# Rescheduling the PE, ScalarE and VectorE work slots within a batch of the hand-synchronised graph-attention kernel

A Trainium2 kernel in raw Bass, reviewed for correctness before it was run.

## The reference

~~~python
import numpy as np
import jax
import jax.numpy as jnp
def _softmax(x, axis=-1):
    return jax.nn.softmax(x, axis=axis)
def _gelu(x):
    return jax.nn.gelu(x, approximate=True)
def _silu(x):
    return jax.nn.silu(x)
def _sigmoid(x):
    return jax.nn.sigmoid(x)
def _layernorm(x, axis=-1, eps=1e-05):
    m = jnp.mean(x, axis=axis, keepdims=True)
    v = jnp.var(x, axis=axis, keepdims=True)
    return (x - m) / jnp.sqrt(v + eps)
def _scatter_add(tgt, idx, src, axis=0):
    return tgt.at[idx].add(src)
def _segment_sum(src, seg, n):
    return jax.ops.segment_sum(src, seg, n)
kernel_name = 'mk_adj_resnorm_d1_adj_r2_34e60a'
def setup_inputs(seed: int=0):
    np.random.seed(seed)
    _w = jnp.asarray
    def _rec_inputs():
        import jax
        import jax.numpy as jnp
        _gk = jax.random.key(seed)
        x = -0.0002928 + 1 * jax.random.normal(jax.random.fold_in(_gk, 1), (16, 512, 256), jnp.float32)
        _a = jax.random.bernoulli(jax.random.fold_in(_gk, 2), 0.00390625, (16, 512, 512))
        _a = jnp.logical_or(_a, jnp.swapaxes(_a, -1, -2))
        _a = jnp.logical_or(_a, jnp.eye(512, dtype=bool))
        adj = _a.astype(jnp.int32)
        return (x, adj)
    x, adj = _rec_inputs()
    def _L0_gnn_setup():
        import jax, jax.numpy as jnp
        import numpy as np
        B, N, D = (8, 512, 256)
        NH = 8
        DK = D // NH
        key = jax.random.key(seed)
        ks = jax.random.split(key, 6)
        x = jax.random.normal(ks[0], (B, N, D), dtype=jnp.float32)
        adj = jax.random.randint(ks[1], (B, N, N), 0, 2, dtype=jnp.int32)
        adj = jnp.maximum(adj, jnp.eye(N, dtype=jnp.int32)[None])
        s = 1.0 / np.sqrt(D)
        Wq = jax.random.normal(ks[2], (D, D), dtype=jnp.float32) * s
        Wk = jax.random.normal(ks[3], (D, D), dtype=jnp.float32) * s
        Wv = jax.random.normal(ks[4], (D, D), dtype=jnp.float32) * s
        Wo = jax.random.normal(ks[5], (D, D), dtype=jnp.float32) * s
        return {'x': x, 'adj': adj, 'Wq': Wq, 'Wk': Wk, 'Wv': Wv, 'Wo': Wo}
    _L0_gnn_all = _L0_gnn_setup()
    _L0_gnn_in = {k: v for k, v in _L0_gnn_all.items() if k in ('Wq', 'Wk', 'Wv', 'Wo')}
    del _L0_gnn_all
    return {'x': x, 'adj': adj, 'L0_gnn_Wq': _L0_gnn_in['Wq'], 'L0_gnn_Wk': _L0_gnn_in['Wk'], 'L0_gnn_Wv': _L0_gnn_in['Wv'], 'L0_gnn_Wo': _L0_gnn_in['Wo']}
def reference(x, adj, L0_gnn_Wq, L0_gnn_Wk, L0_gnn_Wv, L0_gnn_Wo):
    import jax
    import jax.numpy as jnp
    def _L0_gnn_ref(x, adj, Wq, Wk, Wv, Wo):
        import jax, jax.numpy as jnp
        import numpy as np
        B, N, D = (8, 512, 256)
        NH = 8
        DK = D // NH
        b, n, d = x.shape
        sqrt_dk = jnp.asarray(np.sqrt(DK), dtype=x.dtype)
        def heads(t):
            return t.reshape(b, n, NH, DK).transpose(0, 2, 1, 3)
        q = heads(x @ Wq)
        k = heads(x @ Wk)
        v = heads(x @ Wv)
        scores = jnp.einsum('bhnd,bhmd->bhnm', q, k) / sqrt_dk
        mask = adj.astype(bool)[:, None]
        scores = jnp.where(mask, scores, -jnp.inf)
        attn = jax.nn.softmax(scores, axis=-1)
        out = jnp.einsum('bhnm,bhmd->bhnd', attn, v)
        out = out.transpose(0, 2, 1, 3).reshape(b, n, d)
        return jax.nn.relu(out) @ Wo
    x = _layernorm(x + _L0_gnn_ref(x, adj, L0_gnn_Wq, L0_gnn_Wk, L0_gnn_Wv, L0_gnn_Wo), axis=-1)
    return x
_drawn_inputs = setup_inputs
def setup_inputs(seed=0):
    import zlib
    import numpy as np
    out = dict(_drawn_inputs(seed))
    spreads = {}
    factors = {}
    for name, (base, spread) in spreads.items():
        noise = np.random.default_rng([zlib.crc32(name.encode()), seed]).standard_normal(out[name].shape)
        drawn = base * np.exp(spread * noise) if base else spread * noise
        out[name] = jnp.asarray(drawn.astype(out[name].dtype))
    for name, factor in factors.items():
        out[name] = (out[name] * factor).astype(out[name].dtype)
    return out
~~~

## The kernel before

This version passed the check below.

~~~python
from contextlib import ExitStack
import numpy as np
import concourse.bass as bass
from concourse import mybir
F32 = mybir.dt.float32
F32R = mybir.dt.float32r
BF16 = mybir.dt.bfloat16
I32 = mybir.dt.int32
ALU = mybir.AluOpType
ACT = mybir.ActivationFunctionType
P = 128
NEG_EDGE = 1.0e30
EPS = 1e-5
def build(nc, x, adj, wq, wk, wv, wo, out):
    B, N, D = x.shape
    NH, DK = 8, D // 8
    NT = N // P
    DT = D // P
    HG = P // DK
    NG = NH // HG
    GS = NT * HG
    STEPS = NG * GS
    AHEAD = 3
    SCALE = -1.0 / float(np.sqrt(DK))
    assert (NT, DT, HG, NG) == (4, 2, 4, 2)
    x_d = x.rearrange("b (t p) d -> b p t d", p=P)
    adj_d = adj.rearrange("b (t p) m -> b p t m", p=P)
    out_d = out.rearrange("b (t p) d -> b p t d", p=P)
    with ExitStack() as ctx:
        def sb(name, shape, dt=F32):
            return ctx.enter_context(nc.sbuf_tensor(name, shape, dt))
        def sem(name):
            return ctx.enter_context(nc.semaphore(name))
        def psum(name, shape):
            return ctx.enter_context(nc.psum_tensor(name, shape, F32))
        ident = sb("ident", [P, P])
        w_in = sb("w_in", [P, 4, DT, D])
        w_hi = sb("w_hi", [P, 4, DT, D], F32R)
        w_lo = sb("w_lo", [P, 4, DT, D], F32R)
        x_in = sb("x_in", [P, NT, D])
        x_res = sb("x_res", [P, NT, D])
        adj_in = sb("adj_in", [P, NT, N], I32)
        mask = sb("mask", [P, NT, N], BF16)
        xt_hi = sb("xt_hi", [P, DT, N], F32R)
        xt_lo = sb("xt_lo", [P, DT, N], F32R)
        qk_parts = sb("qk_parts", [P, 4, N], F32R)
        HIGH, LOW = (1, 2), (0, 3)
        stacks = sb("stacks", [3 * DK, 2, NH, N], F32R)
        v_sb = sb("v_sb", [P, NT, D])
        masked_sc = sb("masked_sc", [P, 4, N])
        row_min = sb("row_min", [P, STEPS])
        probs = sb("probs", [P, 4, N])
        den = sb("den", [P, NG, GS])
        rden = sb("rden", [P, NG, GS])
        rden_x = sb("rden_x", [P, NG, GS, DK])
        rden_t = sb("rden_t", [P, N])
        probs_t = [sb(f"probs_t{g}", [P, HG, NT, N]) for g in range(NG)]
        relu_t = sb("relu_t", [P, NG, N])
        relu_hi = sb("relu_hi", [P, NG, N], F32R)
        relu_lo = sb("relu_lo", [P, NG, N], F32R)
        z = sb("z", [P, NT, D])
        stats = sb("stats", [P, NT, 6])
        mean_var = sb("mean_var", [P, NT, 2])
        var_eps = sb("var_eps", [P, NT])
        rstd = sb("rstd", [P, NT])
        minus_half = sb("minus_half", [P, NT])
        out_sb = sb("out_sb", [P, NT, D])
        sc_ps = psum("sc_ps", [P, 2, N])
        tr_ps = psum("tr_ps", [P, 2, N])
        av_ps = psum("av_ps", [P, NG, N])
        work_ps = psum("work_ps", [P, 2, N])
        s_const = sem("s_const")
        s_w = sem("s_w")
        s_whi = sem("s_whi")
        s_wlo = sem("s_wlo")
        s_x = sem("s_x")
        s_xres = sem("s_xres")
        s_adj = sem("s_adj")
        s_mask = sem("s_mask")
        s_stack = [sem(f"s_stack{h}") for h in range(HG)]
        s_scored = sem("s_scored")
        s_masked = sem("s_masked")
        s_exped = sem("s_exped")
        s_turned = sem("s_turned")
        s_copied_a = sem("s_copied_a")
        s_copied_v = sem("s_copied_v")
        s_av = sem("s_av")
        s_recip = sem("s_recip")
        s_rdx = sem("s_rdx")
        s_rd = sem("s_rd")
        s_rdc = sem("s_rdc")
        s_relu = sem("s_relu")
        s_rhi = sem("s_rhi")
        s_rlo = sem("s_rlo")
        s_xt = sem("s_xt")
        s_xhi = sem("s_xhi")
        s_xlo = sem("s_xlo")
        s_qk = sem("s_qk")
        s_qkhi = sem("s_qkhi")
        s_qklo = sem("s_qklo")
        s_v = sem("s_v")
        s_vc = sem("s_vc")
        s_y = sem("s_y")
        s_z = sem("s_z")
        s_stats = sem("s_stats")
        s_aggr = sem("s_aggr")
        s_ve = sem("s_ve")
        s_rstd = sem("s_rstd")
        s_norm = sem("s_norm")
        s_out = sem("s_out")
        STACKED = 3 * 16
        block = ctx.enter_context(nc.Block())
        def over_batches(eng, batch):
            batch(0, True, False)
            batch(1, False, False)
            with eng.Fori(2, B - 1) as b:
                batch(b, False, False)
            batch(B - 1, False, True)
        def start_met(instruction):
            return instruction.wait_op(s_const, 1, "sem-ge")
        @block.sync
        def _(sp):
            def load_x(b):
                sp.dma_start(x_in[:], x_d[b]).then_inc(s_x, 16)
            def load_adj(b):
                sp.dma_start(adj_in[:], adj_d[b]).then_inc(s_adj, 16)
            def stack(g):
                pairs = (slice(1, 3), slice(1, 4, 2), slice(0, 3, 2))
                for h in range(HG):
                    for r, parts in enumerate(pairs):
                        sp.dma_start(stacks[r * DK:(r + 1) * DK, :, HG * g + h, :].bitcast(F32),
                                     qk_parts[h * DK:(h + 1) * DK, parts, :].bitcast(F32)
                                     ).then_inc(s_stack[h], 16)
            def stack_g0(b):
                sp.wait_ge(s_qklo, 4 * b + 2)
                stack(0)
            load_x(0)
            for i, w in enumerate((wq, wk, wv, wo)):
                sp.dma_start(w_in[:, i], w.rearrange("(c p) n -> p c n", p=P)).then_inc(s_w, 16)
            load_adj(0)
            stack_g0(0)
            def batch(b, first, last):
                if not last:
                    sp.wait_ge(s_xt, 2 * b + 2)
                    load_x(b + 1)
                    sp.wait_ge(s_mask, NT * b + NT)
                    load_adj(b + 1)
                sp.wait_ge(s_qklo, 4 * b + 4)
                stack(1)
                if not first:
                    sp.wait_ge(s_z, 2 * (b - 1))
                    sp.dma_start(x_res[:], x_d[b - 1]).then_inc(s_xres, 16)
                if not last:
                    stack_g0(b + 1)
                if not first:
                    sp.wait_ge(s_norm, NT * b)
                    sp.dma_start(out_d[b - 1], out_sb[:]).then_inc(s_out, 16)
            over_batches(sp, batch)
            sp.wait_ge(s_z, 2 * (B - 1))
            sp.dma_start(x_res[:], x_d[B - 1]).then_inc(s_xres, 16)
            sp.wait_ge(s_norm, NT * B)
            sp.dma_start(out_d[B - 1], out_sb[:]).then_inc(s_out, 16)
            sp.wait_ge(s_out, 16 * B)
        @block.tensor
        def _(pe):
            def scores(b, s):
                g, t, h = s // GS, s % GS // HG, s % HG
                if t == 0:
                    pe.wait_ge(s_stack[h], STACKED * (2 * b + g + 1))
                if not (isinstance(b, int) and b == 0 and s < 2):
                    pe.wait_ge(s_masked, STEPS * b + s - 1)
                pe.matmul(sc_ps[:, s % 2, :], stacks[:, 0, HG * g + h, t * P:(t + 1) * P],
                          stacks[:, 1, HG * g + h, :], start=True, stop=True).then_inc(s_scored, 1)
            def turn(b, s):
                if not (isinstance(b, int) and b == 0 and s < 2):
                    pe.wait_ge(s_copied_a if s % 2 == 0 else s_copied_v, STEPS // 2 * b + s // 2)
                pe.wait_ge(s_exped, STEPS * b + s + 1)
                for m in range(NT):
                    last = pe.transpose(tr_ps[:, s % 2, m * P:(m + 1) * P],
                                        probs[:, s % 4, m * P:(m + 1) * P], ident[:])
                last.then_inc(s_turned, 1)
            def turn_x(b, c):
                if c == 0:
                    pe.wait_ge(s_x, 16 * (b + 1))
                for t in range(NT):
                    last = pe.transpose(work_ps[:, 1 - c, t * P:(t + 1) * P],
                                        x_in[:, t, c * P:(c + 1) * P], ident[:])
                last.then_inc(s_xt, 1)
            def project_qk(which, g, bank, c):
                for n, (wp, xp) in enumerate(((w_hi, xt_hi), (w_hi, xt_lo), (w_lo, xt_hi))):
                    last = pe.matmul(work_ps[:, bank, :], wp[:, which, c, g * P:(g + 1) * P], xp[:, c, :],
                                     start=(c == 0 and n == 0), stop=(c == DT - 1 and n == 2))
                if c == DT - 1:
                    last.then_inc(s_qk, 1)
            def project_v(half, bank, i):
                t = 2 * half + i
                n = 0
                for c in range(DT):
                    for xp, wp in ((xt_hi, w_hi), (xt_lo, w_hi), (xt_hi, w_lo)):
                        last = pe.matmul(work_ps[:, bank, i * D:(i + 1) * D], xp[:, c, t * P:(t + 1) * P],
                                         wp[:, 2, c, :], start=(n == 0), stop=(n == 3 * DT - 1))
                        n += 1
                if i == 1:
                    last.then_inc(s_v, 1)
            def turn_rden(g, bank):
                for t in range(NT):
                    r = rden_x[:, g, t * HG:(t + 1) * HG, :].rearrange("p h d -> p (h d)")
                    last = pe.transpose(work_ps[:, bank, t * P:(t + 1) * P], r, ident[:])
                last.then_inc(s_rd, 1)
            def attend(g, m):
                for h in range(HG):
                    c0 = (HG * g + h) * DK
                    last = pe.matmul(av_ps[h * DK:(h + 1) * DK, g, :], v_sb[:, m, c0:c0 + DK],
                                     probs_t[g][:, h, m, :], start=(m == 0), stop=(m == NT - 1))
                if m == NT - 1:
                    last.then_inc(s_av, 1)
            def project_out(t):
                i, n = t % 2, 0
                for g in range(NG):
                    for rp, wp in ((relu_hi, w_hi), (relu_hi, w_lo), (relu_lo, w_hi)):
                        last = pe.matmul(av_ps[:, t // 2, i * D:(i + 1) * D], rp[:, g, t * P:(t + 1) * P],
                                         wp[:, 3, g, :], start=(n == 0), stop=(n == 3 * NG - 1))
                        n += 1
                if i == 1:
                    last.then_inc(s_y, 1)
            def all_copied(b):
                pe.wait_ge(s_copied_a, STEPS // 2 * b)
                pe.wait_ge(s_copied_v, STEPS // 2 * b)
            pe.wait_ge(s_const, 2)
            turn_x(0, 0)
            turn_x(0, 1)
            pe.wait_ge(s_wlo, 4)
            pe.wait_ge(s_xhi, 2)
            pe.wait_ge(s_xlo, 2)
            for c in range(DT):
                project_qk(0, 0, 1, c)
            for c in range(DT):
                project_qk(1, 0, 0, c)
            for s in range(AHEAD):
                scores(0, s)
            def batch(b, first, last):
                for s in range(STEPS):
                    ahead = s + AHEAD
                    if ahead < STEPS:
                        scores(b, ahead)
                    elif not last:
                        scores(b + 1, ahead - STEPS)
                    turn(b, s)
                    if s == 0:
                        if first:
                            pe.wait_ge(s_qklo, 2)
                        else:
                            pe.wait_ge(s_rdc, 2 * b - 1)
                        project_qk(0, 1, 0, 0)
                    if s == 1:
                        project_qk(0, 1, 0, 1)
                    if s == 2:
                        project_qk(1, 1, 1, 0)
                    if s == 3:
                        project_qk(1, 1, 1, 1)
                    if s in (4, 5, 6, 8) and not first:
                        if s == 4:
                            all_copied(b)
                            pe.wait_ge(s_z, 2 * b - 2)
                        attend(1, (4, 5, 6, 8).index(s))
                    if s == 7 and not first:
                        pe.wait_ge(s_rdx, 2 * b)
                        pe.wait_ge(s_qklo, 4 * b + 3)
                        turn_rden(1, 0)
                    if s == 9:
                        pe.wait_ge(s_qklo, 4 * b + 4)
                        project_v(0, 1, 0)
                    if s == 10:
                        project_v(0, 1, 1)
                    if s == 11:
                        if first:
                            pe.wait_ge(s_qklo, 3)
                        else:
                            pe.wait_ge(s_rdc, 2 * b)
                        project_v(1, 0, 0)
                    if s == 12:
                        project_v(1, 0, 1)
                    if s == 13 and not last:
                        pe.wait_ge(s_vc, 2 * b + 1)
                        turn_x(b + 1, 0)
                    if s == 14 and not last:
                        pe.wait_ge(s_vc, 2 * b + 2)
                        turn_x(b + 1, 1)
                    if s == 15 and not first:
                        pe.wait_ge(s_rlo, 2 * b)
                        project_out(0)
                    if s == 16 and not first:
                        project_out(1)
                    if s == 17 and not last:
                        pe.wait_ge(s_xhi, 2 * b + 4)
                        pe.wait_ge(s_xlo, 2 * b + 4)
                        project_qk(0, 0, 1, 0)
                    if s == 18 and not last:
                        project_qk(0, 0, 1, 1)
                    if s == 19 and not last:
                        project_qk(1, 0, 0, 0)
                    if s == 20 and not last:
                        project_qk(1, 0, 0, 1)
                    if s in (22, 24, 26, 28):
                        if s == 22:
                            pe.wait_ge(s_copied_a, STEPS // 2 * b + GS // 2)
                            pe.wait_ge(s_copied_v, STEPS // 2 * b + GS // 2)
                            pe.wait_ge(s_vc, 2 * b + 2)
                            if not first:
                                pe.wait_ge(s_z, 2 * b - 1)
                        attend(0, (s - 22) // 2)
                    if s == 21:
                        pe.wait_ge(s_rdx, 2 * b + 1)
                        if not last:
                            pe.wait_ge(s_qklo, 4 * b + 5)
                        turn_rden(0, 1)
                    if s == 23 and not first:
                        project_out(2)
                    if s == 25 and not first:
                        project_out(3)
            over_batches(pe, batch)
            all_copied(B)
            pe.wait_ge(s_z, 2 * (B - 1))
            for m in range(NT):
                attend(1, m)
            pe.wait_ge(s_rdx, 2 * B)
            turn_rden(1, 0)
            pe.wait_ge(s_rlo, 2 * B)
            for t in range(NT):
                project_out(t)
        @block.scalar
        def _(act):
            def exp(b, s, first):
                g = s // GS
                if not first and s % GS == 0:
                    act.wait_ge(s_recip, 2 * b - 1 + g)
                if not (first and s < 4):
                    act.wait_ge(s_turned, STEPS * b + s - 3)
                act.wait_ge(s_masked, STEPS * b + s + 1)
                act.activation(probs[:, s % 4, :], masked_sc[:, s % 4, :], ACT.Exp,
                               bias=row_min[:, s:s + 1], scale=-1.0,
                               accum_out=den[:, g, s % GS:s % GS + 1]).then_inc(s_exped, 1)
            def copy_turned(b, s, first):
                g, t, h = s // GS, s % GS // HG, s % HG
                if s % GS == 0 and not first:
                    act.wait_ge(s_av, 2 * b - 1 + g)
                act.wait_ge(s_turned, STEPS * b + s + 1)
                act.copy(probs_t[g][:, h, :, t * P:(t + 1) * P],
                         tr_ps[:, s % 2, :].rearrange("p (m n) -> p m n", m=NT)).then_inc(s_copied_a, 1)
            def high_x(b, c):
                act.wait_ge(s_xt, 2 * b + c + 1)
                act.copy(xt_hi[:, c, :], work_ps[:, 1 - c, :]).then_inc(s_xhi, 1)
            def high_qk(b, which, g, bank):
                act.wait_ge(s_qk, 4 * b + 2 * g + which + 1)
                act.copy(qk_parts[:, HIGH[which], :], work_ps[:, bank, :]).then_inc(s_qkhi, 1)
            def copy_v(b, half, bank, first):
                if not first:
                    act.wait_ge(s_av, 2 * b)
                act.wait_ge(s_v, 2 * b + half + 1)
                act.copy(v_sb[:, 2 * half:2 * half + 2, :].rearrange("p t d -> p (t d)"),
                         work_ps[:, bank, :]).then_inc(s_vc, 1)
            def copy_rden(n, bank):
                act.wait_ge(s_relu, n)
                act.wait_ge(s_rd, n + 1)
                act.copy(rden_t[:], work_ps[:, bank, :]).then_inc(s_rdc, 1)
            high_x(0, 0)
            high_x(0, 1)
            high_qk(0, 0, 0, 1)
            high_qk(0, 1, 0, 0)
            def batch(b, first, last):
                for s in range(STEPS):
                    exp(b, s, first)
                    if s == 0 and not first:
                        copy_turned(b - 1, STEPS - 2, False)
                    if s % 2 == 0 and s >= 2:
                        copy_turned(b, s - 2, first)
                    if s == 4:
                        high_qk(b, 0, 1, 0)
                    if s == 6:
                        high_qk(b, 1, 1, 1)
                    if s == 10 and not first:
                        copy_rden(2 * b - 1, 0)
                    if s == 12:
                        copy_v(b, 0, 1, first)
                    if s == 14:
                        copy_v(b, 1, 0, first)
                    if s == 15 and not last:
                        high_x(b + 1, 0)
                    if s == 16 and not last:
                        high_x(b + 1, 1)
                    if s == 20 and not last:
                        high_qk(b + 1, 0, 0, 1)
                    if s == 22 and not last:
                        high_qk(b + 1, 1, 0, 0)
                    if s == 24:
                        copy_rden(2 * b, 1)
            over_batches(act, batch)
            copy_turned(B - 1, STEPS - 2, False)
            copy_rden(2 * B - 1, 0)
        @block.vector
        def _(dve):
            def mask_and_min(b, s, first):
                g, t = s // GS, s % GS // HG
                if g == 0 and s % HG == 0:
                    dve.wait_ge(s_mask, NT * b + t + 1)
                if not (first and s < 4):
                    dve.wait_ge(s_exped, STEPS * b + s - 3)
                dve.wait_ge(s_scored, STEPS * b + s + 1)
                start_met(dve.tensor_tensor_reduce(
                    masked_sc[:, s % 4, :], sc_ps[:, s % 2, :], mask[:, t, :], 1.0, 3.0e38,
                    ALU.add, ALU.min, row_min[:, s:s + 1])).then_inc(s_masked, 1)
            def copy_turned(b, s, first):
                g, t, h = s // GS, s % GS // HG, s % HG
                if s % GS == 1 and not first:
                    dve.wait_ge(s_av, 2 * b - 1 + g)
                dve.wait_ge(s_turned, STEPS * b + s + 1)
                dve.tensor_copy(probs_t[g][:, h, :, t * P:(t + 1) * P],
                                tr_ps[:, s % 2, :].rearrange("p (m n) -> p m n", m=NT)).then_inc(s_copied_v, 1)
            def low_x(b, c):
                dve.wait_ge(s_xhi, 2 * b + c + 1)
                dve.tensor_tensor(xt_lo[:, c, :], work_ps[:, 1 - c, :],
                                  xt_hi[:, c, :].bitcast(F32), ALU.subtract).then_inc(s_xlo, 1)
            def low_qk(b, which, g, bank):
                dve.wait_ge(s_qkhi, 4 * b + 2 * g + which + 1)
                dve.tensor_tensor(qk_parts[:, LOW[which], :], work_ps[:, bank, :],
                                  qk_parts[:, HIGH[which], :].bitcast(F32), ALU.subtract).then_inc(s_qklo, 1)
            def invert(b, g, first):
                if not first:
                    dve.wait_ge(s_rdx, 2 * b - 1 + g)
                dve.wait_ge(s_exped, STEPS * b + GS * (g + 1))
                dve.reciprocal(rden[:, g, :], den[:, g, :]).then_inc(s_recip, 1)
            def relu(b, g, first):
                dve.wait_ge(s_rdc, 2 * b + g + 1)
                dve.wait_ge(s_av, 2 * b + g + 1)
                if not first:
                    dve.wait_ge(s_rlo, 2 * b - 1 + g)
                dve.scalar_tensor_tensor(out=relu_t[:, g, :], in0=av_ps[:, g, :], scalar=0.0, in1=rden_t[:],
                                         op0=ALU.max, op1=ALU.mult).then_inc(s_relu, 1)
            def add_residual(b, half):
                two = slice(2 * half, 2 * half + 2)
                if half == 0:
                    dve.wait_ge(s_xres, 16 * (b + 1))
                    dve.wait_ge(s_norm, NT * b)
                dve.wait_ge(s_y, 2 * b + half + 1)
                dve.tensor_tensor(z[:, two, :], av_ps[:, half, :].rearrange("p (t d) -> p t d", t=2),
                                  x_res[:, two, :], ALU.add).then_inc(s_z, 1)
            def node_stats(b, t):
                dve.wait_ge(s_z, 2 * b + t // 2 + 1)
                dve.bn_stats(stats[:, t, :], z[:, t, :]).then_inc(s_stats, 1)
            def node_mean_var(b):
                for t in range(NT):
                    dve.wait_ge(s_stats, NT * b + t + 1)
                    start_met(dve.bn_aggr(mean_var[:, t, :], stats[:, t, :])).then_inc(s_aggr, 1)
            dve.wait_ge(s_w, 4 * 16)
            for i, c in enumerate((SCALE, 1.0, 1.0, 1.0)):
                dve.tensor_scalar(w_hi[:, i], w_in[:, i], c, None, ALU.mult).then_inc(s_whi, 1)
            for i, c in enumerate((SCALE, 1.0, 1.0, 1.0)):
                dve.wait_ge(s_whi, i + 1)
                dve.scalar_tensor_tensor(out=w_lo[:, i], in0=w_in[:, i], scalar=c,
                                         in1=w_hi[:, i].bitcast(F32), op0=ALU.mult,
                                         op1=ALU.subtract).then_inc(s_wlo, 1)
            low_x(0, 0)
            low_x(0, 1)
            low_qk(0, 0, 0, 1)
            low_qk(0, 1, 0, 0)
            def batch(b, first, last):
                for s in range(STEPS):
                    mask_and_min(b, s, first)
                    if s in (0, 2) and not first:
                        copy_turned(b - 1, STEPS - 3 + s, False)
                    if s % 2 == 0 and s >= 4:
                        copy_turned(b, s - 3, first)
                    if s == 1 and not first:
                        invert(b - 1, 1, False)
                    if s == 5:
                        low_qk(b, 0, 1, 0)
                    if s == 7:
                        low_qk(b, 1, 1, 1)
                    if s == 12 and not first:
                        relu(b - 1, 1, False)
                    if s == 17:
                        invert(b, 0, first)
                        if not last:
                            low_x(b + 1, 0)
                    if s == 18 and not last:
                        low_x(b + 1, 1)
                    if s == 20 and not first:
                        add_residual(b - 1, 0)
                    if s == 21 and not last:
                        low_qk(b + 1, 0, 0, 1)
                    if s == 23 and not last:
                        low_qk(b + 1, 1, 0, 0)
                    if s in (25, 26) and not first:
                        node_stats(b - 1, s - 25)
                    if s == 28 and not first:
                        add_residual(b - 1, 1)
                    if s in (29, 30) and not first:
                        node_stats(b - 1, s - 27)
                    if s == 31:
                        if not first:
                            node_mean_var(b - 1)
                        relu(b, 0, first)
            over_batches(dve, batch)
            for s in (STEPS - 3, STEPS - 1):
                copy_turned(B - 1, s, False)
            invert(B - 1, 1, False)
            relu(B - 1, 1, False)
            for half in range(2):
                add_residual(B - 1, half)
            for t in range(NT):
                node_stats(B - 1, t)
            node_mean_var(B - 1)
        @block.gpsimd
        def _(pool):
            pool.memset(ident[:], 0.0).then_inc(s_const, 1)
            pool.wait_ge(s_const, 1)
            pool.affine_select(out=ident[:], in_=ident[:], compare_op=ALU.not_equal, fill=1.0, base=0,
                               pattern=[[-1, P]], channel_multiplier=1).then_inc(s_const, 1)
            pool.memset(minus_half[:], -0.5).then_inc(s_const, 1)
            def make_mask(b, t, first):
                if t == 0:
                    pool.wait_ge(s_adj, 16 * (b + 1))
                if not first:
                    pool.wait_ge(s_masked, STEPS * (b - 1) + GS + HG * (t + 1))
                start_met(pool.tensor_scalar(mask[:, t, :], adj_in[:, t, :], 0.0, NEG_EDGE, ALU.is_equal,
                                             ALU.mult)).then_inc(s_mask, 1)
            def spread_rden(b, g, first):
                if not first:
                    pool.wait_ge(s_rd, 2 * b - 1 + g)
                pool.wait_ge(s_recip, 2 * b + g + 1)
                start_met(pool.tensor_copy(rden_x[:, g], rden[:, g, :].unsqueeze(2).broadcast_to([P, GS, DK]))
                          ).then_inc(s_rdx, 1)
            def split_relu(b, g, first):
                if not first:
                    pool.wait_ge(s_y, 2 * b)
                pool.wait_ge(s_relu, 2 * b + g + 1)
                start_met(pool.tensor_copy(relu_hi[:, g, :], relu_t[:, g, :])).then_inc(s_rhi, 1)
                pool.wait_ge(s_rhi, 2 * b + g + 1)
                pool.tensor_tensor(relu_lo[:, g, :], relu_t[:, g, :], relu_hi[:, g, :].bitcast(F32),
                                   ALU.subtract).then_inc(s_rlo, 1)
            def normalise(b, first):
                pool.wait_ge(s_aggr, NT * (b + 1))
                start_met(pool.tensor_scalar(var_eps[:], mean_var[:, :, 1], EPS, None, ALU.add)).then_inc(s_ve, 1)
                pool.wait_ge(s_ve, b + 1)
                pool.tensor_tensor(rstd[:], var_eps[:], minus_half[:], ALU.pow).then_inc(s_rstd, 1)
                pool.wait_ge(s_rstd, b + 1)
                if not first:
                    pool.wait_ge(s_out, 16 * b)
                for t in range(NT):
                    start_met(pool.tensor_scalar(out_sb[:, t, :], z[:, t, :], mean_var[:, t, 0:1],
                                                 rstd[:, t:t + 1], ALU.subtract, ALU.mult)).then_inc(s_norm, 1)
            for t in range(NT):
                make_mask(0, t, True)
            pool.wait_ge(s_const, 3)
            def batch(b, first, last):
                if not first:
                    spread_rden(b - 1, 1, False)
                    split_relu(b - 1, 0, False)
                    split_relu(b - 1, 1, False)
                spread_rden(b, 0, first)
                if not last:
                    for t in range(NT):
                        make_mask(b + 1, t, False)
                if not first:
                    normalise(b - 1, False)
            over_batches(pool, batch)
            spread_rden(B - 1, 1, False)
            split_relu(B - 1, 0, False)
            split_relu(B - 1, 1, False)
            normalise(B - 1, False)
_INS = ["x", "adj", "L0_gnn_Wq", "L0_gnn_Wk", "L0_gnn_Wv", "L0_gnn_Wo"]
def kernel(**inputs):
    import numpy as _np
    import concourse.bacc as _bacc
    from concourse import mybir as _mybir
    from concourse.bass_utils import run_bass_kernel_spmd as _run
    nc = _bacc.Bacc("TRN2", target_bir_lowering=False, num_devices=1)
    arrays, args = {}, []
    for name in _INS:
        a = _np.ascontiguousarray(inputs[name])
        arrays[f"in_{name}"] = a
        args.append(nc.dram_tensor(f"in_{name}", a.shape, _mybir.dt.from_np(a.dtype), kind="ExternalInput").ap())
    shape = inputs["x"].shape
    o = nc.dram_tensor("out_0", shape, _mybir.dt.float32, kind="ExternalOutput").ap()
    build(nc, *args, o)
    r = _run(nc, [arrays], core_ids=[0])
    return r.results[0]["out_0"]
~~~

## The change

The change packs the extra TensorE work of each 32-step batch into earlier and denser slots, so that the next batch's transposes and Q/K projections start sooner. The group-1 attention matmuls run back to back at steps 4 to 7, the V projection and x transposes move up by one step, and the first Q/K projections of the next batch begin two steps earlier. The first half of the Q projection waits only for the first x chunk. ScalarE and VectorE evacuations move to match, and the output projection and first residual add are spread over steps 14 to 25.

~~~diff
--- before.py
+++ after.py
@@ -257,65 +257,65 @@
                     if s == 2:
                         project_qk(1, 1, 1, 0)
                     if s == 3:
                         project_qk(1, 1, 1, 1)
-                    if s in (4, 5, 6, 8) and not first:
+                    if s in (4, 5, 6, 7) and not first:
                         if s == 4:
                             all_copied(b)
                             pe.wait_ge(s_z, 2 * b - 2)
-                        attend(1, (4, 5, 6, 8).index(s))
-                    if s == 7 and not first:
+                        attend(1, s - 4)
+                    if s == 8 and not first:
                         pe.wait_ge(s_rdx, 2 * b)
                         pe.wait_ge(s_qklo, 4 * b + 3)
                         turn_rden(1, 0)
-                    if s == 9:
+                    if s == 8:
                         pe.wait_ge(s_qklo, 4 * b + 4)
                         project_v(0, 1, 0)
+                    if s == 9:
+                        project_v(0, 1, 1)
                     if s == 10:
-                        project_v(0, 1, 1)
-                    if s == 11:
                         if first:
                             pe.wait_ge(s_qklo, 3)
                         else:
                             pe.wait_ge(s_rdc, 2 * b)
                         project_v(1, 0, 0)
-                    if s == 12:
+                    if s == 11:
                         project_v(1, 0, 1)
-                    if s == 13 and not last:
+                    if s == 12 and not last:
                         pe.wait_ge(s_vc, 2 * b + 1)
                         turn_x(b + 1, 0)
-                    if s == 14 and not last:
+                    if s == 13 and not last:
                         pe.wait_ge(s_vc, 2 * b + 2)
                         turn_x(b + 1, 1)
-                    if s == 15 and not first:
+                    if s == 14 and not first:
                         pe.wait_ge(s_rlo, 2 * b)
                         project_out(0)
-                    if s == 16 and not first:
+                    if s == 19 and not first:
                         project_out(1)
+                    if s == 15 and not last:
+                        pe.wait_ge(s_xlo, 2 * b + 3)
+                        project_qk(0, 0, 1, 0)
+                    if s == 16 and not last:
+                        pe.wait_ge(s_xlo, 2 * b + 4)
+                        project_qk(0, 0, 1, 1)
                     if s == 17 and not last:
-                        pe.wait_ge(s_xhi, 2 * b + 4)
-                        pe.wait_ge(s_xlo, 2 * b + 4)
-                        project_qk(0, 0, 1, 0)
+                        project_qk(1, 0, 0, 0)
                     if s == 18 and not last:
-                        project_qk(0, 0, 1, 1)
-                    if s == 19 and not last:
-                        project_qk(1, 0, 0, 0)
-                    if s == 20 and not last:
                         project_qk(1, 0, 0, 1)
-                    if s in (22, 24, 26, 28):
+                    if s in (22, 23, 24, 26):
                         if s == 22:
                             pe.wait_ge(s_copied_a, STEPS // 2 * b + GS // 2)
                             pe.wait_ge(s_copied_v, STEPS // 2 * b + GS // 2)
                             pe.wait_ge(s_vc, 2 * b + 2)
                             if not first:
                                 pe.wait_ge(s_z, 2 * b - 1)
-                        attend(0, (s - 22) // 2)
+                        attend(0, (22, 23, 24, 26).index(s))
                     if s == 21:
                         pe.wait_ge(s_rdx, 2 * b + 1)
                         if not last:
                             pe.wait_ge(s_qklo, 4 * b + 5)
                         turn_rden(0, 1)
-                    if s == 23 and not first:
+                    if s == 20 and not first:
                         project_out(2)
                     if s == 25 and not first:
                         project_out(3)
             over_batches(pe, batch)
@@ -377,21 +377,20 @@
                     if s == 4:
                         high_qk(b, 0, 1, 0)
                     if s == 6:
                         high_qk(b, 1, 1, 1)
-                    if s == 10 and not first:
+                    if s == 11 and not first:
                         copy_rden(2 * b - 1, 0)
                     if s == 12:
                         copy_v(b, 0, 1, first)
                     if s == 14:
                         copy_v(b, 1, 0, first)
                     if s == 15 and not last:
                         high_x(b + 1, 0)
-                    if s == 16 and not last:
                         high_x(b + 1, 1)
+                    if s == 18 and not last:
+                        high_qk(b + 1, 0, 0, 1)
                     if s == 20 and not last:
-                        high_qk(b + 1, 0, 0, 1)
-                    if s == 22 and not last:
                         high_qk(b + 1, 1, 0, 0)
                     if s == 24:
                         copy_rden(2 * b, 1)
             over_batches(act, batch)
@@ -477,22 +476,22 @@
                     if s == 7:
                         low_qk(b, 1, 1, 1)
                     if s == 12 and not first:
                         relu(b - 1, 1, False)
+                    if s == 16 and not last:
+                        low_x(b + 1, 0)
                     if s == 17:
+                        if not last:
+                            low_x(b + 1, 1)
                         invert(b, 0, first)
-                        if not last:
-                            low_x(b + 1, 0)
-                    if s == 18 and not last:
-                        low_x(b + 1, 1)
-                    if s == 20 and not first:
+                    if s == 19 and not last:
+                        low_qk(b + 1, 0, 0, 1)
+                    if s == 21 and not last:
+                        low_qk(b + 1, 1, 0, 0)
+                    if s == 22 and not first:
                         add_residual(b - 1, 0)
-                    if s == 21 and not last:
-                        low_qk(b + 1, 0, 0, 1)
-                    if s == 23 and not last:
-                        low_qk(b + 1, 1, 0, 0)
-                    if s in (25, 26) and not first:
-                        node_stats(b - 1, s - 25)
+                    if s in (24, 25) and not first:
+                        node_stats(b - 1, s - 24)
                     if s == 28 and not first:
                         add_residual(b - 1, 1)
                     if s in (29, 30) and not first:
                         node_stats(b - 1, s - 27)
~~~

## The check

The check is the build for the chip, then a run in the instruction-level simulator with its race detector on. The run must end, and the outputs must be finite and agree with the reference within bounds. The ways it can end:

A. it passes
B. a data race: two accesses to the same memory (SBUF, PSUM or DRAM) that nothing orders, a PSUM bank conflict among them
C. a semaphore race: a wait that different increments can meet, or an increment or clear that is not ordered with a wait and can change what the wait sees
D. deadlock or hang: instructions wait on each other for ever, whether the build finds the cycle, the simulator stops, or the run times out
E. NaN or inf turns up in an output or on the way
F. wrong values: finite, but they differ from the reference by more than the check allows
G. a read of memory that was never written or still holds another tile's data, or an access out of bounds
H. the build refuses the kernel: no space, an operand or instruction that the hardware rules do not allow, or a check of the builder such as low-precision accumulation
I. the chip stops the program with an error

## The review, before the run

PE at step s first issues `scores(b, s+3)`, which waits for mask s+1. VectorE extras at step s may therefore need only PE work through step s-1. ScalarE extras at step s may need PE work through step s. Every moved item was tested against this rule.

**Deadlock, moved waits (b ≥ 1)**
- PE s=8 `turn_rden(1, 0)` needs `s_rdx` 2b, which follows `invert(b-1,1)` at VectorE s=1. It also needs `s_qklo` 4b+3, and `project_v(0, 1, 0)` behind it then needs 4b+4, from VectorE s=5 and s=7. Safe.
- PE s=10 waits `s_rdc` 2b, now produced at ScalarE s=11. That step needs exp(11), hence mask(11), hence scores(11), which PE issues at s=8. It also needs `s_rd` 2b from PE s=8. No cycle.
- VectorE s=12 `relu(b-1,1)` needs that same copy and `s_av` 2b from PE s=7. Safe.
- PE s=12 and s=13 wait on `s_vc` from ScalarE s=12 and s=14, which need `s_v` from PE s=9 and s=11. Safe.
- ScalarE s=15 now runs both `high_x` copies, fed by PE s=12 and s=13. VectorE s=16 and s=17 run `low_x`, and PE s=15 and s=16 wait for them. Masks 16 and 17 need scores from PE s=13 and s=14. No cycle.
- `high_qk` at ScalarE s=18 and s=20 needs PE s=16 and s=18. `low_qk` follows at VectorE s=19 and s=21.
- `add_residual(b-1,0)` at VectorE s=22 needs `s_y` 2b-1 from PE s=19. PE's `s_z` wait at s=22 follows it.

**work_ps banks**
- Bank 1 goes from V half 0 to x chunk 0 behind `s_vc` 2b+1. It then goes to Q behind `s_xlo` 2b+3, and to `turn_rden(0,1)` behind `s_qklo` 4b+5.
- Dropping the explicit `s_xhi` wait is sound, because `low_x` itself waits on `s_xhi`.
- At s=15 only c=0 of `xt_hi`/`xt_lo` is read, while VectorE may still read bank 0. The banks differ.
- Bank 0 is overwritten at s=17 after `s_xlo` 2b+4. In batch b+1 it is reused behind `s_rdc`, and behind the stack waits that follow `s_qklo` 4b+6.

**qk_parts, the least trusted place**
- `high_qk(b+1,0,0,1)` overwrites data that `stack(1)` DMAs read, and its only guard is `s_qk` 4b+5.
- That increment now comes from PE s=16. The four `s_stack[h]` waits for group 1 sit in scores(16..19), issued at PE s=13..16. scores(b,19) opens step 16, before `project_qk(0, 0, 1, 1)`. One step earlier would race; this is exactly enough.
- `stack_g0(b+1)` increments start after `s_qklo` 4b+6, which follows PE s=18. They cannot meet the earlier stack waits.

**av_ps**
- `project_out(0)` and `project_out(1)` use bank 0 after `s_rlo` 2b, so both relu reads are done. `attend(0,0)` reuses bank 0 only after `s_z` 2b-1.
- `project_out(2)` and `project_out(3)` use bank 1. The one at s=25, inside the `attend(0)` accumulation, touches the other bank, so its start flag clears nothing there.
- Within a bank, `project_out(0)` is complete before the next start flag, which the Trainium skill's PSUM page says clears bits and not data.

**Other buffers**
- `v_sb` is rewritten after `s_av` 2b. `probs_t` copies keep their `s_av` waits.
- `xt_hi`/`xt_lo` are rewritten only after `turn_x`, which follows all `project_v` work.
- `stats` slots s-24 give t=0,1, and s-27 gives t=2,3. `z` is ordered by `s_norm` and `s_z`.

**First and last batches**
- b=0 uses `s_qklo` 4 and then 3, and `s_xlo` 3 and 4, after two prologue increments.
- The last batch skips s=15..18 for `project_qk` but still runs `project_out(1)` at s=19.
- Increment totals per batch are unchanged.

Operands, dtypes, shapes and arithmetic are untouched. Each accumulation group keeps its order and start flag.

Chances: A 93%, B 3%, C 1%, D 2%, E 0%, F 1%, G 0%, H 0%, I 0%.

Forecast: A

## The result

The version passed the check.

## Which parts matter

Each of these was run through the same check:

- the change without its part at lines 261 to 261 (from `if s in (4, 5, 6, 8) and not first:`) of the kernel before: was refused by the build ("IndexError: index 4 for dimension 1 is out of range [0, 4) for [128, 4, 256]. Note bass does not support negative indexing. /   line 321, in _: over_batches(pe, batch) /   line 115, in over_batches: batch(1, False, False)")
- the change without its part at lines 265 to 275 (from `attend(1, (4, 5, 6, 8).index(s))`) of the kernel before: was refused by the build ("ValueError: tuple.index(x): x not in tuple /   line 164, in build: @block.tensor /   line 321, in _: over_batches(pe, batch)")
- the change without its part at lines 281 to 304 (from `if s == 12:`) of the kernel before: was refused by the build ("ValueError: tuple.index(x): x not in tuple /   line 164, in build: @block.tensor /   line 321, in _: over_batches(pe, batch)")

## Why

The version passed, so the build accepted it and the simulator with its race detector found no fault. The ordering below is read from the code. The three leave-out runs test none of that ordering; they bear only on the slot tuples.

**`qk_parts`.** `high_qk(b + 1, 0, 0, 1)` overwrites parts that the `stack(1)` DMAs of batch b read, and the only wait inside it is `s_qk` at 4b+5. `project_qk(0, 0, 1, 1)` at PE s=16 makes that increment. Head h of group 1 is waited for in `scores(b, 16 + h)`, which PE issues at s=13 to 16. The wait for head 3 therefore opens step 16, ahead of the projection. At s=15 the increment would no longer follow that wait. With `high_qk` still at ScalarE s=18 the order would hold all the same, because `copy_turned(b, 16)` just ahead of it waits for turn 16, which PE issues after `scores(b, 19)`. With `high_qk` moved to ScalarE s=17 as well, the copy could overtake the reads of head 3's DMAs (not run).

**x chunks and `work_ps`.** PE s=15 waits `pe.wait_ge(s_xlo, 2 * b + 3)` and touches only chunk 0 and bank 1. PE s=16 waits `2 * b + 4`, which covers its read of chunk 1 and the reuse of bank 0 at s=17. The dropped `s_xhi` wait is implied, because `low_x` waits for `s_xhi` itself. With the s=16 wait missing, PE could read chunk 1 of `xt_lo` early (not run).

**Bank 0 around `turn_rden(1, 0)`.** It is written at PE s=8 behind `s_qklo` 4b+3, copied out at ScalarE s=11, and reused at PE s=10 behind `pe.wait_ge(s_rdc, 2 * b)`. PE at s=10 does wait for a later ScalarE step. That step needs exp(11), then mask(11), then scores(11), which PE issued at s=8, so the chain closes without a cycle.

**Progress between PE and VectorE.** PE step s opens with `scores(b, s + 3)`, which waits for mask s+1, and VectorE issues that mask after its extras of step s. An extra at VectorE step s may therefore need PE work only up to s-1. `add_residual(b - 1, 0)` at s=22 needs `project_out(1)` at PE s=19, well inside the limit. With `project_out(1)` at PE s=22, VectorE would stop in its step-22 extra. PE would stop earlier in its own step 22, at `scores(b, 25)`, waiting for mask 23. Each would then need the other (not run).

**`av_ps`.** `project_out(0)` at s=14 and `project_out(1)` at s=19 fill two column halves of bank 0, and the first group is closed before the second starts. `attend(0, 0)` at s=22 waits `s_z` 2b-1, which `add_residual` raises after reading the bank. `project_out(3)` at s=25 falls between attend steps but writes bank 1.

**Slot tuples.** This is what the leave-out runs decide. Each condition on s has to match the expression that turns s into a block index.
- With the old `if s in (4, 5, 6, 8) and not first:` and the new `attend(1, s - 4)`, s=8 gives block 4, and the build reported "IndexError: index 4 for dimension 1 is out of range [0, 4)".
- With the new tuple and the old `(4, 5, 6, 8).index(s)`, s=7 is missing: "ValueError: tuple.index(x): x not in tuple".
- With the old (22, 24, 26, 28) and the new index tuple, s=28 is missing, with the same error.

All three stopped while the program was being built, so no semaphore or bank in them was ever exercised. No completed run moves one wait or slot alone, so the margins above rest on the code. Nothing shown says whether the new schedule is faster.

## On a chip

The pass does not measure speed, and no timing is shown for either version. The Trainium skill's PSUM page says that two engines on one bank and 32-partition quadrant at the same time raise an error and can corrupt data on the chip; the code keeps them apart with semaphores, part of which are traced above, and no run on a chip is shown.

## The review in hindsight

The forecast of A was right. The deciding step was the rule set at the start of the review: `scores(b, s+3)` waits for mask s+1, so VectorE extras at step s may need only PE work through s-1. Testing the moved items against it settled most of the deadlock question with numbers. The moved `s_rlo` wait at PE s=14 is missing from that list; it rests on `relu(b - 1, 1)` at VectorE s=12 and holds.

The second strong step was naming `qk_parts` as the place to trust least and counting that scores(b,19) opens PE step 16 ahead of `project_qk(0, 0, 1, 1)`. "One step earlier would race" goes too far, and so does calling `s_qk` the only guard: `copy_turned(b, 16)` at ScalarE s=18 waits for a turn that PE issues after `scores(b, 19)`, so moving the projection alone would leave the order intact. Moving `high_qk` one step earlier as well would remove it; no run shows either case.

There is a further gap. The buffer list leaves out `relu_hi`/`relu_lo`, `rden_t` and `rden_x`, whose readers or writers moved with `project_out`, `copy_rden` and `turn_rden`. Their guards are unchanged and hold: `pool.wait_ge(s_y, 2 * b)`, `act.wait_ge(s_relu, n)` and the `s_rd` wait in `spread_rden`. The review also checked the attend index only implicitly, and the leave-out runs show that the tuples and indices had to change together.

## What to carry to other kernels

When work is moved between steps of a hand-synchronised schedule, derive for each engine which steps of the others it may wait for, then test every moved item against that rule. Look for buffers whose reuse is guarded only through another engine's program order, since moving one instruction can remove that guard without any wait line changing. Where a step condition and an index expression describe the same slots, change both together: three runs here with only one side changed were refused by the build.
